# Hand-over between the two attention layers: bf16 weight copies shared between ScalarE and GpSimd, and the order of ScalarE's work around the last value group

A Trainium2 kernel in raw Bass, reviewed for correctness before it was run.

## The reference

~~~python
import numpy as np
import jax
import jax.numpy as jnp
def _softmax(x, axis=-1):
    return jax.nn.softmax(x, axis=axis)
def _gelu(x):
    return jax.nn.gelu(x, approximate=True)
def _silu(x):
    return jax.nn.silu(x)
def _sigmoid(x):
    return jax.nn.sigmoid(x)
def _layernorm(x, axis=-1, eps=1e-05):
    m = jnp.mean(x, axis=axis, keepdims=True)
    v = jnp.var(x, axis=axis, keepdims=True)
    return (x - m) / jnp.sqrt(v + eps)
def _scatter_add(tgt, idx, src, axis=0):
    return tgt.at[idx].add(src)
def _segment_sum(src, seg, n):
    return jax.ops.segment_sum(src, seg, n)
kernel_name = 'mk_adj_resnorm_d2_adj_r2_2f5a1f'
def setup_inputs(seed: int=0):
    np.random.seed(seed)
    _w = jnp.asarray
    def _rec_inputs():
        import jax
        import jax.numpy as jnp
        _gk = jax.random.key(seed)
        x = -9.806e-05 + 1 * jax.random.normal(jax.random.fold_in(_gk, 1), (4096, 64), jnp.float32)
        _a = jax.random.bernoulli(jax.random.fold_in(_gk, 2), 0.000488281, (4096, 4096))
        _a = jnp.logical_or(_a, jnp.swapaxes(_a, -1, -2))
        _a = jnp.logical_or(_a, jnp.eye(4096, dtype=bool))
        adj = _a.astype(jnp.int32)
        return (x, adj)
    x, adj = _rec_inputs()
    def _L0_gnn_setup():
        import jax, jax.numpy as jnp
        import numpy as np
        N = 4096
        D = 64
        NEG_INF = -9000000000000000.0
        LEAKY_SLOPE = 0.01
        key = jax.random.key(seed)
        k1, k2, k3 = jax.random.split(key, 3)
        h = jax.random.normal(k1, (N, D), dtype=jnp.float32)
        adj = jax.random.randint(k2, (N, N), 0, 2, dtype=jnp.int32)
        bound = float(np.sqrt(6.0 / (2 * D + 1)))
        a = jax.random.uniform(k3, (2 * D, 1), dtype=jnp.float32, minval=-bound, maxval=bound)
        return {'h': h, 'adj': adj, 'a': a}
    _L0_gnn_all = _L0_gnn_setup()
    _L0_gnn_in = {k: v for k, v in _L0_gnn_all.items() if k in ('a',)}
    del _L0_gnn_all
    def _L1_gnn_setup():
        import jax, jax.numpy as jnp
        import numpy as np
        ALPHA = 0.2
        NEG_INF = -9000000000000000.0
        key = jax.random.key(seed)
        k1, k2, k3, k4 = jax.random.split(key, 4)
        N, F_IN, F_OUT = (512, 64, 64)
        h = jax.random.normal(k1, (N, F_IN), dtype=jnp.float32)
        adj = jax.random.randint(k2, (N, N), 0, 2, dtype=jnp.int32)
        lim_W = 1.414 * np.sqrt(6.0 / (F_IN + F_OUT))
        W = jax.random.uniform(k3, (F_IN, F_OUT), minval=-lim_W, maxval=lim_W, dtype=jnp.float32)
        lim_a = 1.414 * np.sqrt(6.0 / (2 * F_OUT + 1))
        a = jax.random.uniform(k4, (2 * F_OUT, 1), minval=-lim_a, maxval=lim_a, dtype=jnp.float32)
        return {'h': h, 'adj': adj, 'W': W, 'a': a}
    _L1_gnn_all = _L1_gnn_setup()
    _L1_gnn_in = {k: v for k, v in _L1_gnn_all.items() if k in ('W', 'a')}
    del _L1_gnn_all
    return {'x': x, 'adj': adj, 'L0_gnn_a': _L0_gnn_in['a'], 'L1_gnn_W': _L1_gnn_in['W'], 'L1_gnn_a': _L1_gnn_in['a']}
def reference(x, adj, L0_gnn_a, L1_gnn_W, L1_gnn_a):
    import jax
    import jax.numpy as jnp
    def _L0_gnn_ref(h, adj, a):
        import jax, jax.numpy as jnp
        import numpy as np
        N = 4096
        D = 64
        NEG_INF = -9000000000000000.0
        LEAKY_SLOPE = 0.01
        a1 = a[:D, 0]
        a2 = a[D:, 0]
        src = h @ a1
        dst = h @ a2
        e = src[:, None] + dst[None, :]
        e = jnp.where(e > 0, e, LEAKY_SLOPE * e)
        e = jnp.where(adj > 0, e, NEG_INF)
        attention = jax.nn.softmax(e, axis=1)
        h_prime = attention @ h
        return h_prime
    def _L1_gnn_ref(h, adj, W, a):
        import jax, jax.numpy as jnp
        import numpy as np
        ALPHA = 0.2
        NEG_INF = -9000000000000000.0
        F_OUT = W.shape[1]
        Wh = h @ W
        a1, a2 = (a[:F_OUT, 0], a[F_OUT:, 0])
        e = (Wh @ a1)[:, None] + (Wh @ a2)[None, :]
        e = jax.nn.leaky_relu(e, negative_slope=ALPHA)
        scores = jnp.where(adj > 0, e, jnp.float32(NEG_INF))
        attention = jax.nn.softmax(scores, axis=1)
        h_prime = attention @ Wh
        return jax.nn.elu(h_prime)
    x = _layernorm(x + _L0_gnn_ref(x, adj, L0_gnn_a), axis=-1)
    x = _layernorm(x + _L1_gnn_ref(x, adj, L1_gnn_W, L1_gnn_a), axis=-1)
    return x
_drawn_inputs = setup_inputs
def setup_inputs(seed=0):
    import zlib
    import numpy as np
    out = dict(_drawn_inputs(seed))
    spreads = {}
    factors = {}
    for name, (base, spread) in spreads.items():
        noise = np.random.default_rng([zlib.crc32(name.encode()), seed]).standard_normal(out[name].shape)
        drawn = base * np.exp(spread * noise) if base else spread * noise
        out[name] = jnp.asarray(drawn.astype(out[name].dtype))
    for name, factor in factors.items():
        out[name] = (out[name] * factor).astype(out[name].dtype)
    return out
~~~

## The kernel before

This version passed the check below.

Parts that the change does not touch are left out, as marked.

~~~python
from contextlib import ExitStack
import concourse.bass as bass
from concourse import mybir
P = 128
N = 4096
F = 64
NQ = 8
TI = 4
KB = 8
NB = 4
ROWS = TI * P
KP = 2
NU = KB // KP
UW = KP * P
FD = F + 1
PD = F + 2
SPLIT = 3
WC = SPLIT * FD
SR = 8
MR = 4
SLOPE = (0.01, 0.2)
EPS = 1e-5
BELOW, ABOVE = -40.0, 20.0
LEAST = 1e-30
WORD = 0xFFFFFFFF
NOT_BINARY = 0xC3C3C3C3
NARROW = 0xC4C4C4C4
BIT = (0x20202020, 0x04040404)
WEAKER = 2.0 ** 7
EPI = (13, 17)
CENTRES = 1
LEAD = 2
LOOKS = (3, 5, 6)
LATE_LOOKS = (2, 4, 5, 6, 3)
FEWER = 4
WEIGH = 2
XP = 4
MEAN_STEPS = (4, 5, 6)
LOTS = ((0, 1), (1, 4))
AT_W, AT_A, AT_D = 0, 128, 256
SUMS = 0
ALU = mybir.AluOpType
ACT = mybir.ActivationFunctionType
AX = mybir.AxisListType
F32 = mybir.dt.float32
BF16 = mybir.dt.bfloat16
FP8 = mybir.dt.float8e4
E5M2 = mybir.dt.float8e5
I32 = mybir.dt.int32
U32 = mybir.dt.uint32
U16 = mybir.dt.uint16
U8 = mybir.dt.uint8
I8 = mybir.dt.int8
def fast_attention(nc, x, adj, a0, w1, a1, x1_dram, out, flag, stored):
    with ExitStack() as ctx:
        def sb(name, shape, dt):
            return ctx.enter_context(nc.sbuf_tensor(name, shape, dt))
        def ps(name, shape, dt):
            return ctx.enter_context(nc.psum_tensor(name, shape, dt))
        def sem(name):
            return ctx.enter_context(nc.semaphore(name))
# ... lines 62 to 64 left out
        odd = sb("odd", [P, TI * P], U32)
        neg = sb("neg", [P, SR, ROWS, NB], I8)
        pos = sb("pos", [P, MR, ROWS, NB], I8)
        wmov = sb("wmov", [P, 2, KB * NB, 2 * WC], BF16)
        vsum = sb("vsum", [P, 2, F], F32)
        val = sb("val", [P, KB * NB, FD], F32)
        split = sb("split", [P, 2, NB, 2, 2, FD], F32)
        x_chunks = sb("x_chunks", [P, NQ * TI, F], F32)
        xt = sb("xt", [P, TI // 2, P], F32)
        scr = sb("scr", [P, 2, 2 * TI * FD], F32)
        resid = sb("resid", [P, TI, F], F32)
        xout = sb("xout", [P, TI, F], F32)
# ... lines 77 to 195 left out
        def parts_of(i):
            return split[:, is_odd(i)]
        def weights_of(layer, i):
            return wmov[:, layer].rearrange("p (g b) c -> p g b c", b=NB)[:, i]
        def top_of(i):
            return parts_of(i).rearrange("p b s r c -> p (b s r c)").bitcast(BF16)\
                .rearrange("p (b s r c h) -> p b s r c h", b=NB, s=2, r=2, h=2)[:, :, :, :, :, 1]
# ... lines 203 to 219 left out
        def wide(col, c):
            return col.unsqueeze(2).broadcast_to([P, TI, c])
        def later(count):
            return not isinstance(count, int) or count > 0
        def apart(eng, count):
            if not isinstance(count, int):
                eng.nop(nofuse=True)
        def is_first(q):
            return isinstance(q, int) and q == 0
        def is_second(q):
            return isinstance(q, int) and q == 1
        def is_third(q):
            return isinstance(q, int) and q == 2
        def is_last(q):
            return isinstance(q, int) and q == NQ - 1
        def is_odd(q):
# ... lines 236 to 249 left out
        def next_pair(q, m):
            return (q, m + 1) if m < NU - 1 else (q + 1, 0)
        def pair_ahead(layer, q, k):
            if layer == 1 or k % KP or is_last(q) and k == KB - KP or is_first(q) and k < KB - KP:
                return None
            return next_pair(q, k // KP)
        def mask_at(block):
            return block // KP, block % KP
        def is_weak(g):
            return mask_at(g)[1] == 1
        def lot_of(g):
            return [NB * g < piece * h1 for h0, h1 in LOTS].index(True)
        def b_lots(layer, g):
            if layer == 0:
                return 3 * lot_of(g) + (3 if is_weak(g) else 2)
            return 3 * len(LOTS) + 2 * (g + 1)
        def s_lots(layer, q):
            return 4 if layer else 2
        def before(layer, q):
            if is_first(q):
                return None if layer == 0 else (0, NQ - 1, NQ - 1)
            return layer, q - 1, NQ * layer + q - 1
        def multiply(eng, ops, layer, i):
            n = NQ * layer + i
            g = i
            cs = slice(NB * g, NB * g + NB)
            if layer == 1:
                eng.wait_ge(grp_set, 3 * (g + 1))
            elif i > 1:
                eng.wait_ge(poss, i - 1)
            eng.wait_ge(b_set, b_lots(layer, g))
            if n > 1:
                eng.wait_ge(w_vec, WEIGH * (n - 1))
                eng.wait_ge(w_act, n - 1)
            ops.tensor_tensor(parts_of(i)[:, :, :, 0, :], val[:, cs, :].unsqueeze(2).broadcast_to([P, NB, 2, FD]),
                              bcol[:, :, cs].rearrange("p s b -> p b s").unsqueeze(3).broadcast_to([P, NB, 2, FD]),
                              ALU.mult).then_inc(w_prod, 1)
        def epilogue_sums(eng, ops, layer, q, Q):
            done, base = pdone[layer], EPI[layer] * q
            numf, tmpf = num[:, :, 0:F], tmp[:, :, 0:F]
            if layer == 1 and is_first(q):
                eng.wait_ge(pdone[0], EPI[0] * NQ)
            elif later(q):
                eng.wait_ge(done, base)
            eng.wait_ge(acc_free, TI * (Q + 1))
            eng.wait_ge(a_set, s_lots(layer, q))
            ops.tensor_tensor(num, part[:, :, 0, :], wide(acol[:, layer, 0, q, :], FD), ALU.mult)\
                .then_inc(done, 1)
            ops.tensor_tensor(tmp, part[:, :, 1, :], wide(acol[:, layer, 1, q, :], FD), ALU.mult)\
                .then_inc(done, 1)
            eng.wait_ge(done, base + 2)
            ops.tensor_tensor(num, num, tmp, ALU.add).then_inc(done, 1)
        def epilogue_empty_rows(eng, ops, layer, q, Q):
            done, base = pdone[layer], EPI[layer] * q
            numf, tmpf = num[:, :, 0:F], tmp[:, :, 0:F]
# ... lines 305 to 314 left out
        def epilogue_divide(eng, ops, layer, q, Q):
# ... lines 316 to 333 left out
            if layer == 0:
                ops.tensor_tensor(numf, numf, val[:, TI * q:TI * q + TI, 0:F], ALU.add).then_inc(done, 1)
            else:
                eng.wait_ge(res_landed, 16 * (q + 1))
                ops.tensor_tensor(numf, numf, resid[:, :, :], ALU.add).then_inc(done, 1)
# ... lines 339 to 391 left out
        def _(pool):
            nc.gpsimd.memset(ident[:, :], 0.0).then_inc(ident_zero, 1)
            nc.gpsimd.memset(odd[:, :], 0).then_inc(looked, 1)
            nc.gpsimd.memset(ones[:, :], 1.0).then_inc(ones_set, 1)
            nc.gpsimd.memset(ablk[:, :], 0.0).then_inc(ablk_zero, 1)
            nc.gpsimd.memset(mhalf, -0.5).then_inc(ones_set, 1)
            pool.wait_ge(ident_zero, 1)
            nc.gpsimd.affine_select(out=ident[:, :], in_=ident[:, :], compare_op=ALU.not_equal, fill=1.0,
                                    base=0, pattern=[[-1, P]], channel_multiplier=1).then_inc(ident_set, 1)
            nc.gpsimd.memset(val[:, :, F:FD], 1.0).then_inc(ones_col, 1)
            nc.gpsimd.memset(proj[:, :, :], 0.0).then_inc(proj_zero, 1)
            pool.wait_ge(ones_set, 2)
            def load_adj(q, u, halves=range(KP)):
                if is_second(q):
                    pool.wait_ge(turned, KP * (u + 1))
                elif later(q):
                    pool.wait_ge(packed, pairs(q - 1, u))
                for h in halves:
                    cs = slice(h * P * NB, (h + 1) * P * NB)
                    nc.gpsimd.dma_start(enc8[h][:, u, :, cs], adj_v[q, u][:, :, cs]).then_inc(adj_landed[u][h], 16)
            load_adj(0, 0, (0,))
            pool.wait_ge(a_landed, 16)
            load_adj(0, 0, (1,))
            load_adj(0, 1)
            pool.wait_ge(x_landed[3], 16)
            pool.wait_ge(ones_col, 1)
            for i in range(KB):
                if NB * i % piece == 0:
                    pool.wait_ge(val_set, NB * i // piece + 1)
                multiply(pool, nc.gpsimd, 0, i)
                if i == 1:
                    load_adj(0, 2)
                    load_adj(0, NU - 1)
                    pool.wait_ge(w_landed, 16 * 4)
                    pool.wait_ge(proj_zero, 1)
                    for j in range(2):
                        nc.gpsimd.tensor_copy(proj[j * F:(j + 1) * F, j, 0:F], wl1[j * F:(j + 1) * F, :])\
                            .then_inc(proj_low, 1)
                        pool.wait_ge(proj_low, j + 1)
                if i % KP == 1:
                    load_adj(1, i // KP)
            def body(layer, q):
                done = before(layer, q)
                stages = {0: epilogue_sums, 1: epilogue_empty_rows, 2: epilogue_divide, 4: epilogue_norm,
                          5: epilogue_end}
                loads = {0: (0,), 3: (1,), 5: (2,), 6: (3,)} if layer == 0 and not (is_first(q) or is_last(q)) else {}
                groups = {}
                if layer == 0 and not (is_first(q) or is_second(q) or is_third(q)):
                    groups = {2: (q - 3,), 5: (q - 2,)} if is_last(q) else {2: (q - 3,)}
                for k in range(KB):
                    if k < 5:
                        for u in loads.get(k, ()):
                            load_adj(q + 1, u)
                    if done is not None and k in stages:
                        stages[k](pool, nc.gpsimd, *done)
                    if k >= 5:
                        for u in loads.get(k, ()):
                            load_adj(q + 1, u)
                    for g in groups.get(k, ()):
                        multiply(pool, nc.gpsimd, 1, g)
                    if layer == 0 and k == 6 and q >= 2:
                        add_values(q - 2)
            def change_layers():
                add_values(NQ - 2)
                pool.wait_ge(pdone[0], EPI[0] * NQ - 4)
                multiply(pool, nc.gpsimd, 1, 6)
                pool.wait_ge(pdone[0], EPI[0] * NQ - 3)
                nc.gpsimd.tensor_tensor(rstd, var, mhalf, ALU.pow).then_inc(pdone[0], 1)
                w = weights_of(1, 7).rearrange("p b (s c) -> p b s c", s=2)[:, :, :, 0:2 * FD]
                pool.wait_ge(w_vec, WEIGH * (NQ + 7) + 1)
                nc.gpsimd.tensor_copy(w, top_of(7).rearrange("p b s r c -> p b s (r c)")).then_inc(w_pool, 1)
                add_values(NQ - 1)
            def add_values(g):
                pool.wait_ge(grp_set, 3 * g + 1)
                v = val[:, NB * g:NB * g + NB, 0:F]
                if g == 0:
                    nc.gpsimd.tensor_tensor(vsum[:, :, :], v[:, 0:2], v[:, 2:4], ALU.add).then_inc(val_summed, 1)
                else:
                    for h in range(2):
                        pool.wait_ge(val_summed, 2 * g - 1 + h)
                        nc.gpsimd.tensor_tensor(vsum[:, :, :], vsum[:, :, :], v[:, 2 * h:2 * h + 2], ALU.add)\
                            .then_inc(val_summed, 1)
            for layer in range(2):
                for q in range(NQ):
                    if layer == 1 and is_first(q):
                        change_layers()
                    else:
                        body(layer, q)
            pool.wait_ge(mean_set, 2)
            pool.wait_ge(lone_set, 1)
            pool.wait_ge(packed, pairs(NQ - 1, NU - 1))
            nc.gpsimd.tensor_tensor(lone_mean, wide(lone[:, :], F), meanv[:, :].unsqueeze(1).broadcast_to([P, TI, F]),
                                    ALU.mult).then_inc(lone_mean_set, 1)
            pool.wait_ge(var_end, 1)
            nc.gpsimd.tensor_tensor(rstd, var, mhalf, ALU.pow).then_inc(rstd_end, 1)
        @block.scalar
        def _(act):
# ... lines 489 to 497 left out
            for h in range(1, XP - 1):
                act.wait_ge(x_turned, h)
                nc.scalar.copy(xt_all[:, TI * (h - 1):TI * h, :], acc[h][:, :].rearrange("p (n i) -> p n i", i=P))\
                    .then_inc(xt_act, 1)
            def exps_of_lot(n):
                c0, c1 = (piece * h for h in LOTS[n])
                act.wait_ge(dcen_set, n + 1)
# ... lines 505 to 519 left out
            def exps_of_s(layer, q0, q1):
                act.wait_ge(scen_set, s_lots(layer, q0))
                for side, scale in ((0, 1 - SLOPE[layer]), (1, SLOPE[layer] - 1)):
                    nc.scalar.activation(acol[:, layer, side, q0:q1, :].rearrange("p q t -> p (q t)"),
                                         scen[:, side, TI * q0:TI * q1], ACT.Exp, scale=scale).then_inc(a_set, 1)
            def keep_parts(layer, i):
                n = NQ * layer + i
                w = weights_of(layer, i).rearrange("p b (s c) -> p b s c", s=2)[:, :, :, 0:2 * FD]
                act.wait_ge(w_vec, WEIGH * n + 1)
                nc.scalar.copy(w, top_of(i).rearrange("p b s r c -> p b s (r c)")).then_inc(w_act, 1)
            def copy_turned(g):
                act.wait_ge(rows_turned, g + 1)
                if later(g):
                    act.wait_ge(projected, g)
                apart(act, g)
                nc.scalar.copy(xt[:, :, :], pg[:, 0:TI * F].rearrange("p (h i) -> p h i", i=P)).then_inc(xt_set, 1)
            def group_values(g):
                act.wait_ge(projected, g + 1)
                apart(act, g)
                v = pg[:, 0:TI * PD].rearrange("p (b c) -> p b c", c=PD)
                vv = val[:, :, :].rearrange("p (g b) c -> p g b c", b=NB)
                dd = dcol[:, 1, :].rearrange("p (g b) -> p g b", b=NB)
                nc.scalar.copy(vv[:, g, :, 0:F], v[:, :, 0:F]).then_inc(grp_set, 1)
                nc.scalar.copy(dd[:, g, :], v[:, :, F]).then_inc(grp_set, 1)
                nc.scalar.copy(scol[:, 1, g, :], v[:, :, F + 1]).then_inc(grp_set, 1)
            def elu(q):
                act.wait_ge(pdone[1], EPI[1] * q + 9)
                nc.scalar.activation(tmp[:, :, 0:F], tmp[:, :, 0:F], ACT.Exp).then_inc(elu_exp, 1)
            def compare(layer, q, k):
                Q = NQ * layer + q
                u = KB * Q + k
                if k == 0:
                    act.wait_ge(spread, Q + 1)
                if layer == 0 and is_first(q):
                    act.wait_ge(d_set, lot_of(k) + 1)
                if later(u - SR + 1):
                    act.wait_ge(mm_done, u - SR + 1)
                apart(act, q)
                for b in range(NB):
                    c = NB * k + b
                    ins = nc.scalar.activation(neg[:, k % SR, :, b], srcb[:, q % 2, :], ACT.Sign,
                                               bias=dcol[:, layer, c:c + 1])
                ins.then_inc(signs, 1)
            def body(layer, q):
                done = before(layer, q)
                for k in range(KB):
                    if layer == 1 and is_first(q) and k == KB - 1:
                        copy_turned(NQ - 1)
                        group_values(NQ - 1)
                        exps_of_group(NQ - 1, 1)
                    if layer == 0 and is_first(q) and k == 0:
                        exps_of_lot(0)
                    compare(layer, q, k)
                    if layer == 0 and is_first(q):
                        if k == 1:
                            exps_of_lot(1)
                        keep_parts(0, k)
                        if k == 1:
                            act.wait_ge(wt_turned, 1)
                            act.wait_ge(s_set, 3)
                            nc.scalar.copy(wt[:, :], prep[0:F, AT_W:AT_W + P]).then_inc(wt_copied, 1)
                        if k == 6:
                            exps_of_s(0, 0, NQ)
                    if layer == 0 and not (is_first(q) or is_second(q) or is_last(q)):
                        if k == 6:
                            exps_of_group(q - 2, is_odd(q))
                    if layer == 0 and is_last(q):
                        if k == 4:
                            exps_of_group(q - 2, 1)
                        if k == 5:
                            keep_parts(1, q - 3)
                    if layer == 1 and is_first(q):
                        if k == 0:
                            group_values(NQ - 2)
                        if k == 2:
                            exps_of_group(NQ - 2, 0)
                        if k in (0, 6):
                            keep_parts(1, {0: 5, 6: 6}[k])
                    if layer == 1 and is_second(q) and k == 1:
                        exps_of_s(1, 0, NQ)
                    if layer == 0 and done is not None and k == 0 and not is_second(q):
                        group_values(q - 2)
                    if layer == 0 and done is not None and k == KB - 1:
                        copy_turned(done[1])
                        if not (is_second(q) or is_third(q) or is_last(q)):
                            keep_parts(1, q - 3)
                    if done is not None and done[0] == 1 and k == 5:
                        elu(done[1])
            all_supertiles(act, body)
            act.wait_ge(pdone[1], EPI[1] * (NQ - 1))
            for t in range(TI - 1):
                act.wait_ge(tile_summed, t + 1)
                nc.scalar.activation(num[:, t, :], part[:, t, 0, :], ACT.Copy, scale=acol[:, 1, 0, NQ - 1, t:t + 1])\
                    .then_inc(side_scaled, 1)
            act.wait_ge(low_end, 1)
            nc.scalar.activation(tmp[:, :, 0:F], tmp[:, :, 0:F], ACT.Exp).then_inc(elu_exp, 1)
        @block.vector
        def _(dve):
            def look(n, made):
# ... lines 619 to 622 left out
            def pack(q, m):
                for h in range(KP):
                    dve.wait_ge(adj_landed[m][h], 16 * (q + 1))
                if not (is_second(q) and m < 2):
                    dve.wait_ge(turned, pieces(q, m) - 2)
                apart(dve, q)
# ... lines 629 to 636 left out
            def extract_single(k):
                dve.wait_ge(turned, k + 1)
                words, kept = tb[:, :, :].rearrange("p t i -> p (t i)").bitcast(U32), mask_t[:, 0, k // KP, :]
                if k % KP == 0:
                    nc.vector.tensor_scalar(kept, words, WORD, None, ALU.bitwise_and).then_inc(masked, 1)
                else:
                    dve.wait_ge(masked, k)
                    nc.vector.scalar_tensor_tensor(kept, words, NARROW, kept, ALU.bitwise_and, ALU.bitwise_or)\
# ... lines 645 to 680 left out
            def centre_lot(n):
                c0, c1 = (piece * h for h in LOTS[n])
                dve.wait_ge(d_set, n + 1)
                centre(0, dcen[:, c0:c1], dcol[:, 0, c0:c1])
            def set_scur(Q, layer, q):
                if later(Q):
                    dve.wait_ge(spread, Q)
                nc.vector.tensor_copy(scur[:, :], scol[:, layer, q, :]).then_inc(scur_set, 1)
            def weigh(layer, i):
# ... lines 690 to 694 left out
                nc.vector.tensor_tensor(rest, both[:, :, :, 0, :], top[:, :, :, 0, :], ALU.subtract)\
                    .then_inc(w_vec, 1)
                dve.wait_ge(w_vec, WEIGH * n + 1)
                nc.vector.tensor_tensor(w[:, :, :, 2, :], rest, top[:, :, :, 1, :], ALU.subtract)\
                    .then_inc(w_vec, 1)
            def negative(layer, q, k):
                u = KB * (NQ * layer + q) + k
                m, bit = mask_at(k)
                dve.wait_ge(signs, u + 1)
                if layer == 0:
                    dve.wait_ge(masked, k + 1 if is_first(q) else pieces(q, m))
                nc.vector.scalar_tensor_tensor(neg32[:, k % SR, :], mask_t[:, q, m, :], BIT[bit],
                                               neg32[:, k % SR, :], ALU.bitwise_and, ALU.bitwise_and)\
                    .then_inc(negs, 1)
            def positive(layer, q, k):
                u = KB * (NQ * layer + q) + k
                m, bit = mask_at(k)
                if later(u - MR + 1):
                    dve.wait_ge(mm_done, u - MR + 1)
                dve.wait_ge(negs, u + 1)
                nc.vector.scalar_tensor_tensor(pos32[:, k % MR, :], mask_t[:, q, m, :], BIT[bit],
                                               neg32[:, k % SR, :], ALU.bitwise_and, ALU.bitwise_xor)\
                    .then_inc(poss, 1)
            def sum_parts(layer, q, Q, tiles=range(TI)):
# ... lines 719 to 722 left out
                for t in tiles:
                    if t < TI - 1:
                        dve.wait_ge(acc_ready, (TI - 1) * Q + t + 1)
                    else:
                        dve.wait_ge(mm_done, KB * (Q + 1))
                    nc.vector.tensor_reduce(
                        part[:, t, :, :],
# ... lines 730 to 774 left out
            dve.wait_ge(d_mult, 1)
            nc.vector.tensor_reduce(dcol[:, 0, 0:piece], d_prod[:, :], AX.X, ALU.add).then_inc(d_set, 1)
            dve.wait_ge(d_set, 1)
            find_max(0, piece)
            sum_s(0)
# ... lines 780 to 820 left out
            def body(layer, q):
# ... lines 822 to 824 left out
                Q = NQ * layer + q
                done = before(layer, q)
                for k in range(KB):
# ... lines 828 to 840 left out
                    elif k and pair_ahead(layer, q, k - 1):
                        extract(*pair_ahead(layer, q, k - 1))
                    if done is not None and k == SUMS:
                        sum_parts(*done, range(TI // 2, TI))
                    if layer == 0 and is_first(q) and k < KB - 1:
                        weigh(0, k + 1)
                    if layer == 0 and is_first(q) and k < len(LOTS) - 1:
                        take_pieces(k + 1)
                        centre_lot(k + 1)
                    if done is not None and done[0] == 0:
                        if k == 2:
                            take_reciprocal(*done[0:2])
                        if k == 3:
                            take_stats(*done)
                    if layer == 0 and is_third(q) and k in LOOKS:
                        look(LOOKS.index(k), pieces(1, NU - 1))
                    if layer == 1 and not is_first(q):
                        if is_second(q) and k in sorted(LATE_LOOKS[:FEWER]):
                            look(len(LOOKS) + sorted(LATE_LOOKS[:FEWER]).index(k), pieces(NQ - 1, NU - 1))
                        if not (is_second(q) or is_last(q)) and k in LATE_LOOKS:
                            look(5 * q - 10 + len(LOOKS) + FEWER + sorted(LATE_LOOKS).index(k), pieces(NQ - 1, NU - 1))
                        if is_last(q) and k == 3:
                            judge()
                        if is_last(q) and k == KB - 1:
                            set_flag()
                    if layer == 1 and is_second(q) and k == 1:
# ... lines 867 to 883 left out
                            find_limits(0)
                    if k == 2:
                        if layer == 0 and is_first(q):
                            dve.wait_ge(s_set, 2)
                        if not is_last(q):
                            set_scur(Q + 1, layer, q + 1)
                        elif layer == 0:
                            set_scur(NQ, 1, 0)
                    if layer == 0 and is_third(q):
                        if k == 1:
                            dve.wait_ge(grp_set, 3 * CENTRES)
                            find_max(1, NB * CENTRES)
                        if k == 2:
                            spread_max(1)
                        if k == 3:
                            take_max(1)
                    if layer == 0 and not (is_first(q) or is_second(q)):
                        if k == (1 if is_last(q) else 4):
                            dve.wait_ge(grp_set, 3 * (q - 1))
                            apart(dve, q)
                            centre_group(q - 2)
                        if k == (4 if is_last(q) else 6) and not is_third(q):
                            weigh(1, q - 3)
                        if k == 6 and is_last(q):
                            weigh(1, q - 2)
            def finish():
                q, Q = NQ - 1, 2 * NQ - 1
                numf, tmpf = num[:, :, 0:F], tmp[:, :, 0:F]
                dve.wait_ge(pdone[1], EPI[1] * (q - 1) + 2)
                dve.wait_ge(a_set, s_lots(1, q))
                def sum_tile(t):
                    if t < TI - 1:
                        dve.wait_ge(acc_ready, (TI - 1) * Q + t + 1)
                    else:
                        dve.wait_ge(mm_done, KB * (Q + 1))
                    nc.vector.tensor_reduce(
                        part[:, t, :, :],
                        acc[t][:, 0:2 * WC].rearrange("p (s r c) -> p s c r", s=2, r=SPLIT),
                        AX.X, ALU.add).then_inc(tile_summed, 1)
                def add_sides(t):
                    dve.wait_ge(side_scaled, t + 1)
                    nc.vector.scalar_tensor_tensor(num[:, t, :], part[:, t, 1, :], acol[:, 1, 1, q, t:t + 1],
                                                   num[:, t, :], ALU.mult, ALU.add).then_inc(tile_added, 1)
                sum_tile(0)
                for t in range(1, TI):
# ... lines 929 to 968 left out
        def _(pe):
            def turn_words(words, piece):
                if later(piece):
                    pe.wait_ge(masked, piece)
                for t in range(TI):
# ... lines 974 to 981 left out
            def spread_rows(Q, bank):
                pe.wait_ge(scur_set, Q + 1)
                if later(Q - 1):
                    pe.wait_ge(signs, KB * (Q - 1))
                elif Q == 1:
                    pe.wait_ge(proj_set, 2)
                for t in range(TI):
                    ins = nc.tensor.transpose(srcb[:, bank, t * P:(t + 1) * P], scur[:, t:t + 1].broadcast_to([P, P]),
                                              ident[:, :])
                ins.then_inc(spread, 1)
            def turn_stat(layer):
                pe.wait_ge(stat_set, layer + 1)
# ... lines 994 to 998 left out
            def turn_group(g):
                pe.wait_ge(pdone[0], EPI[0] * (g + 1))
                if later(g):
                    pe.wait_ge(grp_set, 3 * g)
                else:
                    pe.wait_ge(mean_set, 1)
                if is_second(g):
                    pe.wait_ge(cmax_set, 2)
                apart(pe, g)
                for h in range(TI // 2):
                    ins = nc.tensor.transpose(pg[:, h * P:(h + 1) * P],
                                              xout[:, 2 * h:2 * h + 2, :].rearrange("p t d -> p (t d)"), ident[:, :])
                ins.then_inc(rows_turned, 1)
            def project_group(g):
                if is_first(g):
                    pe.wait_ge(proj_low, 2)
                pe.wait_ge(xt_set, g + 1)
                for h in range(TI // 2):
                    ins = nc.tensor.matmul(pg[:, 2 * h * PD:2 * (h + 1) * PD], xt[:, h, :],
                                           proj[:, :, :].rearrange("p t c -> p (t c)"), start=True, stop=True)
                ins.then_inc(projected, 1)
            def products(layer, q, k, between):
                Q = NQ * layer + q
                u = KB * Q + k
                pe.wait_ge(poss, u + 1)
                apart(pe, q)
                if is_first(q):
                    pe.wait_ge(w_vec, WEIGH * (NQ * layer + k + 1))
                    if layer == 1 and k == KB - 1:
                        pe.wait_ge(w_pool, 1)
                    else:
                        pe.wait_ge(w_act, NQ * layer + k + 1)
                for t in range(TI):
                    if t == TI // 2:
                        between()
                    if k == 0 and later(Q):
                        pe.wait_ge(acc_free, TI * (Q - 1) + t + 1)
                        apart(pe, q)
                    for b in range(NB):
                        c = NB * k + b
                        for side, m in enumerate((pos8[:, k % MR], neg8[:, k % SR])):
                            first = k == 0 and b == 0 and side == 0
                            last = k == KB - 1 and b == NB - 1 and side == 1
                            ins = nc.tensor.matmul(
                                acc[t][:, side * WC:(side + 1) * WC], m[:, t * P:(t + 1) * P, b],
                                wmov[:, layer, c, side * WC:(side + 1) * WC], start=first, stop=last, skip_group_check=True)
                    if k == KB - 1 and t < TI - 1:
                        ins.then_inc(acc_ready, 1)
                ins.then_inc(mm_done, 1)
            def one_tile(t, k):
                for b in range(NB):
                    c = NB * k + b
                    for side, m in enumerate((pos8[:, k % MR], neg8[:, k % SR])):
                        last = k == KB - 1 and b == NB - 1 and side == 1
                        ins = nc.tensor.matmul(
# ... lines 1054 to 1056 left out
            def last_two_steps():
# ... lines 1058 to 1065 left out
                one_tile(2, KB - 1).then_inc(acc_ready, 1)
                one_tile(3, KB - 2).then_inc(mm_done, 1)
                one_tile(3, KB - 1).then_inc(mm_done, 1)
            def mean_pass(h):
                pe.wait_ge(x_landed[h], 16)
# ... lines 1071 to 1081 left out
            def project_piece(h):
                if h < XP - 1:
                    pe.wait_ge(xt_act, h)
                else:
                    pe.wait_ge(xt_dve, 1)
                for n in range(TI * (h - 1), TI * h):
# ... lines 1088 to 1107 left out
            def body(layer, q):
                Q = NQ * layer + q
# ... lines 1110 to 1158 left out
def general_attention(nc, x, adj, a0, w1, a1, out):
    R = N // P
    G = R // TI
    NV = 10
    ROW_STEPS = (4, 8)
    with ExitStack() as ctx:
        def sb(name, shape, dt):
            return ctx.enter_context(nc.sbuf_tensor(name, shape, dt))
        def sem(name):
            return ctx.enter_context(nc.semaphore(name))
# ... lines 1169 to 1194 left out
        spread_ps = ctx.enter_context(nc.psum_tensor("g_spread_ps", [P, TI, P], F32))
        turn_ps = ctx.enter_context(nc.psum_tensor("g_turn_ps", [P, 2, TI, P], F32))
        sum_ps = ctx.enter_context(nc.psum_tensor("g_sum_ps", [P, F], F32))
        xct_ps = ctx.enter_context(nc.psum_tensor("g_xct_ps", [F, P], F32))
        h_ps = ctx.enter_context(nc.psum_tensor("g_h_ps", [P, F], F32))
# ... lines 1200 to 1250 left out
        @block.gpsimd
        def _(pool):
            nc.gpsimd.memset(ident[:, :], 0.0).then_inc(ident_zero, 1)
            nc.gpsimd.memset(mhalf[:, :], -0.5).then_inc(constants, 1)
            pool.wait_ge(ident_zero, 1)
            nc.gpsimd.affine_select(out=ident[:, :], in_=ident[:, :], compare_op=ALU.not_equal, fill=1.0,
                                    base=0, pattern=[[-1, P]], channel_multiplier=1).then_inc(constants, 1)
            pool.wait_ge(constants, 2)
            with pool.Fori(0, 2 * R) as n:
                pool.wait_ge(var_set, n + 1)
                nc.gpsimd.tensor_tensor(rstd[:, :], var[:, :], mhalf[:, :], ALU.pow).then_inc(rstd_set, 1)
        @block.scalar
        def _(act):
# ... lines 1264 to 1417 left out
def program(nc, x, adj, a0, w1, a1, x1_dram, out):
    with nc.sbuf_tensor("spread_flag", [1, 1], I32) as flag, nc.semaphore("stored") as stored:
# ... lines 1420 to 1422 left out
        with nc.If(too_far > 0):
            nc.gpsimd.wait_ge(stored, 16 * 2 * NQ)
            general_attention(nc, x, adj, a0, w1, a1, out)
def kernel(x, adj, L0_gnn_a, L1_gnn_W, L1_gnn_a):
# ... lines 1427 to 1432 left out
    for name, a in (("x", x), ("adj", adj), ("a0", L0_gnn_a), ("w1", L1_gnn_W), ("a1", L1_gnn_a)):
        a = _np.ascontiguousarray(a)
        arrays[f"in_{name}"] = a
        args.append(nc.dram_tensor(f"in_{name}", a.shape, _mybir.dt.from_np(a.dtype), kind="ExternalInput").ap())
    args.append(nc.dram_tensor("x1_rows", (N, F), F32, kind="Internal").ap())
    args.append(nc.dram_tensor("out_0", (N, F), F32, kind="ExternalOutput").ap())
# ... lines 1439 to 1442 left out
~~~

## The change

The change takes load off ScalarE at the boundary between layer 0 and layer 1. The bf16 weight copies of groups 4 and 5 of layer 1 move to GpSimd, which already made group 7's (`LATE`, `keep_late`), and the waits on `w_act` and `w_pool` are recounted to match. On ScalarE, the last group's turned rows are copied before the group 6 weights. The last step's `compare` is split in two, so that half of its sign work runs while VectorE centres the last group and before `exps_of_group`.

~~~diff
--- before.py
+++ after.py
@@ -34,8 +34,9 @@
 LATE_LOOKS = (2, 4, 5, 6, 3)
 FEWER = 4
 WEIGH = 2
 XP = 4
+LATE = (4, 5, 7)
 MEAN_STEPS = (4, 5, 6)
 LOTS = ((0, 1), (1, 4))
 AT_W, AT_A, AT_D = 0, 128, 256
 SUMS = 0
@@ -279,9 +280,12 @@
                 eng.wait_ge(poss, i - 1)
             eng.wait_ge(b_set, b_lots(layer, g))
             if n > 1:
                 eng.wait_ge(w_vec, WEIGH * (n - 1))
-                eng.wait_ge(w_act, n - 1)
+                if layer == 1 and i - 2 in LATE:
+                    eng.wait_ge(w_pool, LATE.index(i - 2) + 1)
+                else:
+                    eng.wait_ge(w_act, n - 1)
             ops.tensor_tensor(parts_of(i)[:, :, :, 0, :], val[:, cs, :].unsqueeze(2).broadcast_to([P, NB, 2, FD]),
                               bcol[:, :, cs].rearrange("p s b -> p b s").unsqueeze(3).broadcast_to([P, NB, 2, FD]),
                               ALU.mult).then_inc(w_prod, 1)
         def epilogue_sums(eng, ops, layer, q, Q):
@@ -451,17 +455,21 @@
                         multiply(pool, nc.gpsimd, 1, g)
                     if layer == 0 and k == 6 and q >= 2:
                         add_values(q - 2)
             def change_layers():
+                keep_late(4)
+                keep_late(5)
                 add_values(NQ - 2)
                 pool.wait_ge(pdone[0], EPI[0] * NQ - 4)
                 multiply(pool, nc.gpsimd, 1, 6)
                 pool.wait_ge(pdone[0], EPI[0] * NQ - 3)
                 nc.gpsimd.tensor_tensor(rstd, var, mhalf, ALU.pow).then_inc(pdone[0], 1)
-                w = weights_of(1, 7).rearrange("p b (s c) -> p b s c", s=2)[:, :, :, 0:2 * FD]
-                pool.wait_ge(w_vec, WEIGH * (NQ + 7) + 1)
-                nc.gpsimd.tensor_copy(w, top_of(7).rearrange("p b s r c -> p b s (r c)")).then_inc(w_pool, 1)
                 add_values(NQ - 1)
+                keep_late(7)
+            def keep_late(i):
+                w = weights_of(1, i).rearrange("p b (s c) -> p b s c", s=2)[:, :, :, 0:2 * FD]
+                pool.wait_ge(w_vec, WEIGH * (NQ + i) + 1)
+                nc.gpsimd.tensor_copy(w, top_of(i).rearrange("p b s r c -> p b s (r c)")).then_inc(w_pool, 1)
             def add_values(g):
                 pool.wait_ge(grp_set, 3 * g + 1)
                 v = val[:, NB * g:NB * g + NB, 0:F]
                 if g == 0:
@@ -544,33 +552,39 @@
                 nc.scalar.copy(scol[:, 1, g, :], v[:, :, F + 1]).then_inc(grp_set, 1)
             def elu(q):
                 act.wait_ge(pdone[1], EPI[1] * q + 9)
                 nc.scalar.activation(tmp[:, :, 0:F], tmp[:, :, 0:F], ACT.Exp).then_inc(elu_exp, 1)
-            def compare(layer, q, k):
+            def compare(layer, q, k, blocks=range(NB)):
                 Q = NQ * layer + q
                 u = KB * Q + k
-                if k == 0:
-                    act.wait_ge(spread, Q + 1)
-                if layer == 0 and is_first(q):
-                    act.wait_ge(d_set, lot_of(k) + 1)
-                if later(u - SR + 1):
-                    act.wait_ge(mm_done, u - SR + 1)
-                apart(act, q)
-                for b in range(NB):
+                if blocks[0] == 0:
+                    if k == 0:
+                        act.wait_ge(spread, Q + 1)
+                    if layer == 0 and is_first(q):
+                        act.wait_ge(d_set, lot_of(k) + 1)
+                    if later(u - SR + 1):
+                        act.wait_ge(mm_done, u - SR + 1)
+                    apart(act, q)
+                for b in blocks:
                     c = NB * k + b
                     ins = nc.scalar.activation(neg[:, k % SR, :, b], srcb[:, q % 2, :], ACT.Sign,
                                                bias=dcol[:, layer, c:c + 1])
-                ins.then_inc(signs, 1)
+                if blocks[-1] == NB - 1:
+                    ins.then_inc(signs, 1)
             def body(layer, q):
                 done = before(layer, q)
                 for k in range(KB):
                     if layer == 1 and is_first(q) and k == KB - 1:
                         copy_turned(NQ - 1)
+                        keep_parts(1, 6)
                         group_values(NQ - 1)
+                        compare(layer, q, k, range(0, NB // 2))
                         exps_of_group(NQ - 1, 1)
-                    if layer == 0 and is_first(q) and k == 0:
-                        exps_of_lot(0)
-                    compare(layer, q, k)
+                        compare(layer, q, k, range(NB // 2, NB))
+                    else:
+                        if layer == 0 and is_first(q) and k == 0:
+                            exps_of_lot(0)
+                        compare(layer, q, k)
                     if layer == 0 and is_first(q):
                         if k == 1:
                             exps_of_lot(1)
                         keep_parts(0, k)
@@ -585,17 +599,13 @@
                             exps_of_group(q - 2, is_odd(q))
                     if layer == 0 and is_last(q):
                         if k == 4:
                             exps_of_group(q - 2, 1)
-                        if k == 5:
-                            keep_parts(1, q - 3)
                     if layer == 1 and is_first(q):
                         if k == 0:
                             group_values(NQ - 2)
                         if k == 2:
                             exps_of_group(NQ - 2, 0)
-                        if k in (0, 6):
-                            keep_parts(1, {0: 5, 6: 6}[k])
                     if layer == 1 and is_second(q) and k == 1:
                         exps_of_s(1, 0, NQ)
                     if layer == 0 and done is not None and k == 0 and not is_second(q):
                         group_values(q - 2)
@@ -901,11 +911,11 @@
                         if k == (1 if is_last(q) else 4):
                             dve.wait_ge(grp_set, 3 * (q - 1))
                             apart(dve, q)
                             centre_group(q - 2)
-                        if k == (4 if is_last(q) else 6) and not is_third(q):
+                        if k == 6 and not is_third(q):
                             weigh(1, q - 3)
-                        if k == 6 and is_last(q):
+                        if k == 7 and is_last(q):
                             weigh(1, q - 2)
             def finish():
                 q, Q = NQ - 1, 2 * NQ - 1
                 numf, tmpf = num[:, :, 0:F], tmp[:, :, 0:F]
@@ -1023,12 +1033,12 @@
                 pe.wait_ge(poss, u + 1)
                 apart(pe, q)
                 if is_first(q):
                     pe.wait_ge(w_vec, WEIGH * (NQ * layer + k + 1))
-                    if layer == 1 and k == KB - 1:
-                        pe.wait_ge(w_pool, 1)
+                    if layer == 1 and k in LATE:
+                        pe.wait_ge(w_pool, LATE.index(k) + 1)
                     else:
-                        pe.wait_ge(w_act, NQ * layer + k + 1)
+                        pe.wait_ge(w_act, NQ * layer + k + 1 - (sum(i < k for i in LATE) if layer == 1 else 0))
                 for t in range(TI):
                     if t == TI // 2:
                         between()
                     if k == 0 and later(Q):
~~~

## The check

The check is the build for the chip, then a run in the instruction-level simulator with its race detector on. The run must end, and the outputs must be finite and agree with the reference within bounds. The ways it can end:

A. it passes
B. a data race: two accesses to the same memory (SBUF, PSUM or DRAM) that nothing orders, a PSUM bank conflict among them
C. a semaphore race: a wait that different increments can meet, or an increment or clear that is not ordered with a wait and can change what the wait sees
D. deadlock or hang: instructions wait on each other for ever, whether the build finds the cycle, the simulator stops, or the run times out
E. NaN or inf turns up in an output or on the way
F. wrong values: finite, but they differ from the reference by more than the check allows
G. a read of memory that was never written or still holds another tile's data, or an access out of bounds
H. the build refuses the kernel: no space, an operand or instruction that the hardware rules do not allow, or a check of the builder such as low-precision accumulation
I. the chip stops the program with an error

## The review, before the run

**`split` slots.** `multiply(1, i)` overwrites slot i mod 2, so it needs `weigh` and the weight copy of i-2 finished.
- For i = 2..5 it waits for `w_act` >= 9..12. ScalarE makes 8 copies in layer 0, then groups 0, 1, 2, 3 at q = 3..6, so these counts are met by exactly the right copies.
- For i = 6 and 7 it waits for `w_pool` >= 1 and 2, which are groups 4 and 5.
- `w_vec` >= 2(n-1) covers `weigh`. Safe.

**PE waits on `wmov`.** With the new subtraction, layer 1 waits are:
- k = 0..3: `w_act` 9..12.
- k = 4, 5: `w_pool` 1, 2.
- k = 6: `w_act` 15 - 2 = 13, which is `keep_parts(1, 6)`.
- k = 7: `w_pool` 3.

Each semaphore is raised by one engine in order. Safe.

**GpSimd order.** `keep_late(4)` and `keep_late(5)` wait for `w_vec` 25 and 27. VectorE produces these at q = 7, k = 6 and k = 7. Their products were issued at k = 2 and k = 5 of the same supertile, so there is no cycle. `keep_late(7)` now follows `add_values(NQ - 1)`, which needs only `grp_set` 22 beside GpSimd's own `val_summed` increments. Nothing ScalarE needs for that waits for `keep_late(7)`. Safe.

**Possible cycle.** `products(1, 0, 6)` waits for `keep_parts(1, 6)`, which now follows `copy_turned(7)` and so needs `turn_group(7)`. If PE issued that turn inside or after step 6, the kernel would hang. The PE body is left out. Placing the copy before `group_values(7)` fits a turn before step 6 and a projection inside it. This is a moderate doubt only.

**Split `compare`.** The range tests put the waits in the first half and the `signs` increment after block 3, so the count stays one per step. `neg` slot 7 is protected by `mm_done` >= 64. Safe.

**`dcol` in the first half: least trust.** ScalarE's new order at layer 1, q = 0, k = 7 is `group_values(NQ - 1)`, then `compare(layer, q, k, range(0, NB // 2))`, then `exps_of_group(NQ - 1, 1)`.
- `group_values(7)` writes `dcol[:, 1, 28:32]` through `nc.scalar.copy(dd[:, g, :], v[:, :, F]).then_inc(grp_set, 1)`, the 23rd increment of `grp_set`.
- The first half reads columns 28 and 29 of that row as `bias=dcol[:, layer, c:c + 1]`. Only the `scol` copy stands between.
- The waits available are few. `spread` applies only at k = 0 and `d_set` only in layer 0. `apart` does nothing for an integer q. `mm_done` >= 64 was satisfied by the end of layer 0 and says nothing about this copy.
- No wait on `grp_set` >= 23 exists on ScalarE here.

Previously `exps_of_group` came first. Its body is not shown, but it consumes the centred values VectorE makes after waiting for `grp_set`, so its wait should have ordered the `dcol` write before the bias read. For groups 0..6 such a wait still falls between write and read. The split removes it for blocks 28 and 29.

Issue order on one engine is not completion. The Trainium skill's VectorE page states that a same-engine read after write needs a semaphore, and measures stale per-partition scalars, including a ScalarE accumulator output used as the next scale. The intervening copy may hide this on silicon, but it gives the detector no ordering edge.

The rest of the kernel waits for its own engine's increments: `dve.wait_ge(negs, u + 1)` in `positive`, `pool.wait_ge(val_summed, ...)`, `dve.wait_ge(w_vec, WEIGH * n + 1)`. The cure would be `act.wait_ge(grp_set, 3 * NQ)` before the first half.

**Dtypes, bounds, numerics.** `keep_late` is the former group 7 GpSimd copy with another index. No shape or arithmetic changes.

A 24%, B 62%, C 2%, D 8%, E 1%, F 1%, G 1%, H 1%, I 0%.

Forecast: B.

## The result

The version failed with a data race.

~~~text
RaceCondition: Single-core race (core 0)
READ(dcol) without proper synchronization with prior op WRITE(dcol) which is Activation instruction #365, but this READ is only synchronized with Activation instructions through #362.
Prior Instruction I-1423 : ACT TensorCopy out=[dt.float32@dcol_set+60:[[64, 128], [1, 4]]] in=[dt.float32@pg_set+64:[[512, 128], [66, 4]]]  update:S[grp_set]++1
Current Instruction I-1426 : ACT Activation wait:S[mm_done]>=64 out=[dt.int8@neg_set+14336:[[16384, 128], [4, 512]]] in=[dt.float32@srcb_set:[[1024, 128], [1, 512]], dt.float32@dcol_set+60:[[64, 128], [1, 1]], 1, 0] func=ActivationFunctionType.Sign 
~~~

## The repair

A later version passed the same check. Against the failing version:

~~~diff
--- before.py
+++ after.py
@@ -571,18 +571,19 @@
                 if blocks[-1] == NB - 1:
                     ins.then_inc(signs, 1)
             def body(layer, q):
                 done = before(layer, q)
                 for k in range(KB):
                     if layer == 1 and is_first(q) and k == KB - 1:
                         copy_turned(NQ - 1)
                         keep_parts(1, 6)
                         group_values(NQ - 1)
+                        act.wait_ge(grp_set, 3 * NQ)
                         compare(layer, q, k, range(0, NB // 2))
                         exps_of_group(NQ - 1, 1)
                         compare(layer, q, k, range(NB // 2, NB))
                     else:
                         if layer == 0 and is_first(q) and k == 0:
                             exps_of_lot(0)
                         compare(layer, q, k)
                     if layer == 0 and is_first(q):
                         if k == 1:
~~~

## Why

The fault lies in ScalarE's work at layer 1, q = 0, k = 7. The new order there is `group_values(NQ - 1)`, then `compare(layer, q, k, range(0, NB // 2))`, then `exps_of_group(NQ - 1, 1)`.

The write is `nc.scalar.copy(dd[:, g, :], v[:, :, F]).then_inc(grp_set, 1)` with g = 7. `dcol` has 64 words per partition: layer 1 starts at 32, and group 7 starts at column 28. The copy therefore writes four words from 32 + 28 = 60, which is the tool's `out=[dt.float32@dcol_set+60:[[64, 128], [1, 4]]]`.

The read is the first activation of the first half, with `bias=dcol[:, layer, c:c + 1]`. Here c = NB * k + b = 28, which is word 60 again. The tool's `neg_set+14336` confirms the step: slot 7 of `neg` starts at 7 * 512 * 4 = 14336, and b is 0. Its `wait:S[mm_done]>=64` also agrees: u = 8 * 8 + 7 = 71, and u - SR + 1 = 64.

Between write and read stands only the `scol` copy, and no wait that depends on the `dcol` copy:
- `mm_done` >= 64 means that PE has finished all 64 steps of layer 0. It says nothing about a `dcol` write made in layer 1.
- The `spread` wait applies only at k = 0, and the `d_set` wait only in layer 0.
- `apart` emits nothing for an integer q, and the checker does not take issue order as an order between two ScalarE instructions.

So the tool reports the read as `only synchronized with Activation instructions through #362`, while the write is #365. If the count covers ScalarE's compute instructions only, #365 is the `dcol` copy, #364 the value copy, #363 `keep_parts(1, 6)` and #362 `copy_turned(7)`. That last one is reached through `act.wait_ge(projected, g + 1)`, because PE waited for `xt_set`. This numbering fits but is not proven.

The version before the change passed with the same copy and the same waits in `compare`. Of the calls shown, only `exps_of_group(NQ - 1, 1)` and the `scol` copy stood between the two accesses there. By elimination, a wait inside `exps_of_group` supplied the order, and the split moved two of the four blocks ahead of it. The body of that function is not shown.

The repair adds one line, `act.wait_ge(grp_set, 3 * NQ)`, before the first half. `group_values` raises `grp_set` three times per group, so the `dcol` copy of group 7 makes the 23rd increment and the `scol` copy the 24th. Reaching 24 means that both copies have completed. This is a cure: the wait depends on the completion of the write itself. It cannot hang on its own place in the program, since all 24 increments belong to ScalarE instructions issued earlier. A wait for 23 should also order this read (not run).

The rest of the change has nothing to do with the fault. `LATE`, `keep_late`, the recounted `w_act` and `w_pool` waits, the moved `weigh` calls and the later `keep_parts(1, 6)` all remain in the version that passed. The second half of `compare` still follows `exps_of_group`. The runs do not show whether blocks 28 and 29 ever read stale values.

## On a chip

It could do harm, but nothing shown settles it: a stale bias in columns 28 and 29 could flip signs in `neg` and give wrong attention weights. The Trainium skill's page "VectorE: DVE Perf Modes" measures stale per-partition operands between consecutive instructions of one engine without a semaphore, and says that one intervening VectorE op removes the effect. Here one ScalarE copy intervenes, and this pair on ScalarE is not measured.

## The review in hindsight

The review was right, and named the write, the read and the later repair line. The deciding step was to list every wait that could stand between `group_values(7)` and the first half of `compare`, and to reject each with a reason from the code: `mm_done` >= 64 belongs to layer 0, `spread` needs k = 0, `d_set` needs layer 0, and `apart` is empty for an integer q.

One step was weaker than it needed to be. The review argued from what `exps_of_group` "consumes", although its body is left out. Elimination is firmer: the earlier version passed with the same copy and the same waits in `compare`, so the order had to come from the call that the split moved aside. The moderate doubt about a PE cycle is also closed: the version that passed differs from the failing one by one ScalarE wait.

## What to carry to other kernels

When a change moves an instruction ahead of a call on the same engine, check which waits inside that call also ordered the moved instruction's operands, including small ones such as a per-partition bias. Program order on one engine gave no ordering in the run above. Find a wait that the producer's own increment must satisfy, and count that increment; a wait on another semaphore met long before does not serve.
